# A change to a kernel

A Trainium2 kernel in raw Bass. Each change is traced through the code before it is run; then its result is given, and at the end why.

## The inputs

From the reference program:

~~~python
kernel_name = 'mk_audio_tower_d2_tok_audfeat768_r4_840298'
~~~

The reference program's inputs, by name, type and shape:

~~~text
x: float32 [64, 90, 375]
L0_tok_W: float32 [192, 1440]
L0_tok_b: float32 [192]
L0_attn_W_qkv: float32 [192, 576]
L0_attn_b_qkv: float32 [576]
L0_attn_W_out: float32 [192, 192]
L0_attn_b_out: float32 [192]
L0_ffn_gate_w: float32 [8, 192]
L0_ffn_w13: float32 [8, 1024, 192]
L0_ffn_w2: float32 [8, 192, 512]
L0_ffn_norm_w: float32 [8, 192]
L1_attn_norm_w: float32 [4, 192]
L1_attn_norm_b: float32 [4, 192]
L1_attn_in_proj_w: float32 [4, 768, 192]
L1_attn_conv_w: float32 [4, 384, 4]
L1_attn_conv_b: float32 [4, 384]
L1_attn_x_proj_w: float32 [4, 44, 384]
L1_attn_dt_proj_w: float32 [4, 384, 12]
L1_attn_dt_proj_b: float32 [4, 384]
L1_attn_A_log: float32 [4, 384, 16]
L1_attn_D_skip: float32 [4, 384]
L1_attn_out_proj_w: float32 [4, 192, 384]
L1_attn_norm_f_w: float32 [192]
L1_attn_norm_f_b: float32 [192]
L1_ffn_Wg: float32 [8, 192]
L1_ffn_bg: float32 [8]
L1_ffn_W1: float32 [8, 192, 768]
L1_ffn_b1: float32 [8, 768]
L1_ffn_W2: float32 [8, 768, 192]
L1_ffn_b2: float32 [8, 192]
~~~

## The kernel

This version passes the check below. Parts that the changes do not touch are left out, as marked.

~~~python
from contextlib import ExitStack
import numpy as np
import concourse.bass as bass
from concourse import mybir
ALU = mybir.AluOpType
ACT = mybir.ActivationFunctionType
AX = mybir.AxisListType
F32 = mybir.dt.float32
BF16 = mybir.dt.bfloat16
U32 = mybir.dt.uint32
SEQS, CHANNELS, SAMPLES, PATCH = 64, 90, 375, 16
T = SAMPLES // PATCH
N = SEQS * T
D = 192
DH = D // 2
CB = 16
CT = CB * T
NC = N // CT
GB = 4
GT = GB * T
NG = N // GT
GC = CT // GT
HEADS, HD = 12, 16
QT = 3
E = 8
# ... lines 26 to 28 left out
LAYERS, DI, DS, DCONV, DTR = 4, 384, 16, 4, 12
# ... lines 30 to 45 left out
def start_at_one(eng, *semaphores):
    for semaphore in semaphores:
        eng.sem_inc(semaphore, 1)
class Norm:
    def __init__(self, nc, sb, sem, name, consts, mean_bank, var_bank, rep_bank, eps, gain=1.0):
        self.nc, self.consts, self.eps, self.gain = nc, consts, eps, gain
# ... lines 52 to 62 left out
        self.summed = sem(name + "_summed")
# ... lines 64 to 67 left out
        self.spread = sem(name + "_spread")
        self.scaled = sem(name + "_scaled")
    def pe_mean(self, pe, src):
        for k in range(2):
            mm = pe.matmul(self.mean_bank[0:DH, 0:CT], self.consts["mean"][:, 0:DH], src[:, k], start=(k == 0), stop=(k == 1))
        mm.then_inc(self.meaned, 1)
    def pe_square(self, pe, n, sq):
# ... lines 75 to 79 left out
        mm.then_inc(self.summed, 1)
    def pe_spread(self, pe, n):
        pe.wait_ge(self.inverted if self.gain == 1.0 else self.gained, n + 1)
        for g in range(GC):
            mm = pe.matmul(self.rep_bank[0:DH, g * GT:(g + 1) * GT], self.inv_gain[:, g:g + 1].broadcast_to([GT, DH]),
                           self.consts["ident"][0:GT, 0:GT], start=True, stop=True)
        mm.then_inc(self.spread, 1)
    def dve_centre(self, dve, n, xc, src):
        dve.wait_ge(self.meaned, n + 1)
        dve.tensor_tensor(xc, src, self.mean_bank[0:DH, 0:CT].unsqueeze(1).broadcast_to([DH, 2, CT]),
# ... lines 90 to 93 left out
    def dve_eps(self, dve, n):
        dve.wait_ge(self.summed, n + 1)
# ... lines 96 to 105 left out
            dve.tensor_scalar(self.inv_gain[:], self.inv[:], self.gain, None, ALU.mult).then_inc(self.gained, 1)
    def dve_scale(self, dve, n, dst, xc):
        dve.wait_ge(self.spread, n + 1)
        dve.tensor_tensor(dst, xc, self.rep_bank[0:DH, 0:CT].unsqueeze(1).broadcast_to([DH, 2, CT]),
                          ALU.mult).then_inc(self.scaled, 1)
def chunk(tile, c):
    return tile[:, :, bass.ds(c * CT, CT)]
def whole_norm(norm, src, xc, sq, dst, centred=True, n0=0, first=None):
    def on_pe(pe):
        for c in range(NC):
            if centred:
                if first is not None:
                    first(pe, c)
                if c >= 1:
                    pe.wait_ge(norm.centred, n0 + c)
                norm.pe_mean(pe, chunk(src, c))
            norm.pe_square(pe, n0 + c, chunk(sq, c))
            norm.pe_spread(pe, n0 + c)
    def on_dve(dve):
        for c in range(NC):
            if centred:
                norm.dve_centre(dve, n0 + c, chunk(xc, c), chunk(src, c))
            norm.dve_eps(dve, n0 + c)
            norm.dve_invert(dve, n0 + c)
            if centred:
                dve.wait_ge(norm.centred, n0 + c + 1)
            norm.dve_scale(dve, n0 + c, chunk(dst, c), chunk(xc, c))
    def on_act(act):
        for c in range(NC):
            if centred:
                norm.act_square(act, n0 + c, chunk(sq, c), chunk(xc, c))
            else:
# ... lines 138 to 185 stand in the diff
        sb = lambda name, shape, dt=F32: ctx.enter_context(nc.sbuf_tensor(name, shape, dt))
        sem = ctx.enter_context(Semaphores(nc))
        wqk = sb("wqk", [DH, 2, 2 * QT, 128])
        bqk = sb("bqk", [128, 2 * QT])
        wv = sb("wv", [DH, 2, D])
        bv = sb("bv", [GT, D])
        wo = sb("wo", [DH, 2, D])
        bo = sb("bo", [DH, 2])
        cos_sin = sb("cos_sin", [128, 2, CT])
        xc = sb("at_xc", [DH, 2, N])
        sq = sb("at_sq", [DH, 2, N])
        xn = sb("at_xn", [DH, 2, N])
        xl = sb("at_chunk", [DH, 2, CT])
        biased_t = sb("qk_biased", [128, 2, CT])
        t1 = sb("rope_cos_part", [128, 2, CT])
        t2 = sb("rope_sin_part", [128, 2, CT])
        qm = sb("q_one_head", [128, HEADS, CT])
        kt = sb("k_heads", [128, QT, CT])
        va = sb("v_and_one", [GT, GC, HEADS, HD + 1])
        sm = sb("scores", [GT, 2, 4, GT])
        sx = sb("scores_less_max", [GT, 2, 4, GT])
        ex = sb("exps", [GT, 2, 4, GT])
        pt = sb("exps_turned", [GT, 2, 4, GT])
        mx = sb("score_max", [GT, 2, 4])
        rec = sb("inverse_sums", [GT, HEADS])
        cn = sb("context", [GT, HEADS, HD])
        cx = sb("context_turned", [DH, 2, CT])
        norm = Norm(nc, sb, sem, "at", consts, banks[0], banks[1], banks[2], LN_EPS)
        on_pe, on_dve, on_act = whole_norm(norm, stream, xc, sq, xn)
        landed = sem("at_weights_landed")
        zeroed = sem("at_zeroed")
# ... lines 217 to 239 left out
        block = ctx.enter_context(nc.Block())
# ... lines 241 to 243 left out
        def _(sp):
            for dst, src in ((wqk, qk_w), (bqk, qk_b), (wv, v_w), (bv, v_b), (wo, out_w), (bo, out_b), (cos_sin, rope)):
                sp.dma_start(dst[:], src).then_inc(landed, 16)
        @block.gpsimd
        def _(pool):
            pool.memset(qm[:], 0.0).then_inc(zeroed, 1)
            pool.memset(va[:], 1.0).then_inc(zeroed, 1)
            pool.wait_ge(landed, 16 * 7)
            with pool.Fori(0, NC) as c:
                for j in range(J):
                    pool.wait_ge(biased, J * c + j + 1)
                    if j >= 2:
                        pool.wait_ge(roped, J * c + j)
                    else:
                        pool.wait_ge(roped, J * c + 1)
                    pool.tensor_tensor(t1[:, j % 2], biased_t[:, j % 2], cos_sin[:, 0], ALU.mult).then_inc(cos_done, 1)
                for u in range(U):
                    b = u % 2
                    pool.wait_ge(maxed, U * c + u + 1)
                    pool.wait_ge(masked, U * c + u + 1)
                    if u >= 2:
                        pool.wait_ge(exped, U * c + u - 1)
                    pool.tensor_tensor(sx[:, b], sm[:, b], mx[:, b].unsqueeze(2).broadcast_to([GT, 4, GT]),
                                       ALU.subtract).then_inc(lessened, 1)
        @block.tensor
        def _(pe):
            start_at_one(pe, v_summed, mixed)
            on_pe(pe)
            pe.wait_ge(landed, 16 * 7)
            with pe.Fori(0, NC) as c:
# ... lines 274 to 349 left out
        def _(act):
            on_act(act)
            act.wait_ge(landed, 16 * 7)
            act.wait_ge(norm.scaled, NC)
            with act.Fori(0, NC) as c:
                act.wait_ge(v_summed, GC * c + 1)
                act.activation(xl[:], chunk(xn, c), ACT.Copy).then_inc(copied, 1)
                for j in range(J):
                    act.wait_ge(projected, J * c + j + 1)
                    if j >= 2:
                        act.wait_ge(turned, J * c + j - 1)
                        act.wait_ge(cos_done, J * c + j - 1)
                    act.activation(biased_t[:, j % 2], banks[j % 2][:, 0:CT], ACT.Identity, bias=bqk[:, j:j + 1]).then_inc(biased, 1)
                for u in range(U + 4):
                    if u < U:
                        act.wait_ge(lessened, U * c + u + 1)
                        if u >= 2:
                            act.wait_ge(exps_turned, U * c + u - 1)
                        act.activation(ex[:, u % 2], sx[:, u % 2], ACT.Exp).then_inc(exped, 1)
                    if 1 <= u <= U:
                        v = u - 1
                        act.wait_ge(exps_turned, U * c + v + 1)
                        if v >= 2:
                            act.wait_ge(mixed, U * c + v)
                        act.activation(pt[:, v % 2].rearrange("p a b -> p (a b)"), banks[2 + v % 2][0:GT, 0:4 * GT], ACT.Copy).then_inc(exps_stored, 1)
                    if u >= 6 and (u - 6) % QT == 0:
                        store_context(act, c, (u - 6) // QT)
        @block.vector
        def _(dve):
            start_at_one(dve, roped, added)
            on_dve(dve)
            dve.wait_ge(landed, 16 * 7)
            dve.wait_ge(zeroed, 2)
            with dve.Fori(0, NC) as c:
                dve.wait_ge(mixed, U * c + 1)
                for j in range(J):
# ... lines 386 to 390 left out
                    if j < QT:
                        for i in range(4):
                            q = slice(32 * i, 32 * i + 32)
                            last = dve.tensor_tensor(qm[q, 4 * j + i], t1[q, b], t2[q, b], ALU.add)
                    else:
                        last = dve.tensor_tensor(kt[:, j - QT], t1[:, b], t2[:, b], ALU.add)
                    last.then_inc(roped, 1)
# ... lines 398 to 401 left out
                def norm_context(g):
                    dve.wait_ge(mixed, U * c + QT * (g + 1) + 1)
                    heads = banks[6][0:GT, 0:HEADS * (HD + 1)].rearrange("p (h d) -> p h d", h=HEADS)
                    dve.reciprocal(rec[:].unsqueeze(2), heads[:, :, HD:HD + 1]).then_inc(inverted, 1)
# ... lines 406 to 408 left out
                    dve.tensor_tensor(cn[:], heads[:, :, 0:HD], rec[:].unsqueeze(2).broadcast_to([GT, HEADS, HD]),
                                      ALU.mult).then_inc(normed, 1)
                for u in range(U):
# ... lines 412 to 415 left out
                    dve.scalar_tensor_tensor(sm[:, b], banks[b][0:GT, 0:4 * GT].rearrange("p (i t) -> p i t", i=4), HD ** -0.5,
                                             consts["mask"][:].unsqueeze(1).broadcast_to([GT, 4, GT]),
# ... lines 418 to 424 left out
                for m in range(2):
                    dve.wait_ge(out_summed, 2 * c + m + 1)
                    half = stream[:, m, bass.ds(c * CT, CT)]
                    dve.scalar_tensor_tensor(half, banks[4 + m][0:DH, 0:CT], bo[:, m:m + 1], half, ALU.add, ALU.add).then_inc(added, 1)
def route(nc, tag, banks, consts, xn, gate_w, gate_b, weights_rep, weights_t, capacity):
    with ExitStack() as ctx:
        sb = lambda name, shape, dt=F32: ctx.enter_context(nc.sbuf_tensor(f"{tag}_{name}", shape, dt))
        sem = ctx.enter_context(Semaphores(nc, tag + "_"))
# ... lines 433 to 449 left out
        landed = sem("gate_landed")
# ... lines 451 to 460 left out
        stored = sem("weights_rep_stored")
        block = ctx.enter_context(nc.Block())
        last_of = lambda tile, k: tile[:, :, k:k + 1].broadcast_to([GT, NG, E])
        @block.sync
        def _(sp):
            sp.dma_start(gw[:], gate_w).then_inc(landed, 16)
            if gate_b is not None:
                sp.dma_start(gb[:], gate_b).then_inc(landed, 16)
        all_landed = 16 if gate_b is None else 32
        @block.tensor
        def _(pe):
            pe.wait_ge(landed, all_landed)
            for g in range(NG):
                for k in range(2):
                    mm = pe.matmul(banks[0][0:GT, g * E:(g + 1) * E], xn[:, k, g * GT:(g + 1) * GT], gw[:, k], start=(k == 0), stop=(k == 1))
            mm.then_inc(logits_summed, 1)
            if capacity is not None:
                pe.wait_ge(chosen_ready, 1)
                flat = chosen[:].rearrange("p g e -> p (g e)")
                pe.matmul(banks[1][0:GT, 0:NG * E], consts["before"][:], flat, start=True, stop=True)
                pe.matmul(banks[2][0:GT, 0:NG * E], consts["ones"][0:GT, 0:GT], flat, start=True, stop=True).then_inc(counted, 1)
            pe.wait_ge(ready, 1)
            for c in range(NC):
                for i in range(GC):
                    mm = pe.transpose(banks[4 + c][0:E, i * GT:(i + 1) * GT], cw[:, c * GC + i], consts["ident"][0:GT, 0:GT])
                mm.then_inc(turned, 1)
            for c in range(NC):
                pe.wait_ge(turned_stored, c + 1)
                for e in range(E):
                    n = c * E + e
                    if n >= 2:
                        pe.wait_ge(stored, n - 1)
                    pe.matmul(banks[n % 2][0:DH, 0:CT], consts["pick"][:, e], weights_t[:, c * CT:(c + 1) * CT],
                              start=True, stop=True).then_inc(repeated, 1)
        @block.scalar
        def _(act):
            act.wait_ge(less_ready, 1)
            act.activation(ex[:], less[:], ACT.Exp).then_inc(exped, 1)
            for c in range(NC):
                for e in range(E):
                    n = c * E + e
                    act.wait_ge(repeated, n + 1)
                    act.activation(weights_rep[:, e, c * CT:(c + 1) * CT], banks[n % 2][0:DH, 0:CT], ACT.Copy).then_inc(stored, 1)
        @block.vector
        def _(dve):
# ... lines 506 to 510 left out
            dve.wait_ge(landed, all_landed)
            dve.wait_ge(logits_summed, 1)
            summed = banks[0][0:GT, 0:NG * E].rearrange("p (g e) -> p g e", e=E)
            if gate_b is None:
                then(dve.tensor_copy(lg[:], summed))
            else:
                then(dve.tensor_tensor(lg[:], summed, gb[:].unsqueeze(1).broadcast_to([GT, NG, E]), ALU.add))
            for g in range(NG):
                last = dve.max(top[:, g], lg[:, g])
            then(last)
            dve.tensor_tensor(less[:], lg[:], last_of(top, 0), ALU.subtract).then_inc(less_ready, 1)
            for g in range(NG):
                last = dve.max_index(ti[:, g], top[:, g], lg[:, g])
            then(last)
            then(dve.tensor_copy(tf[:], ti[:, :, 0:2]))
            names = consts["expert_names"][:].unsqueeze(1).broadcast_to([GT, NG, E])
# ... lines 527 to 534 left out
            if capacity is None:
                dve.tensor_tensor(cw[:], sel[:], inv[:].unsqueeze(2).broadcast_to([GT, NG, E]), ALU.mult).then_inc(ready, 1)
            else:
# ... lines 538 to 549 left out
                dve.tensor_tensor(cw[:], sel[:], inv[:].unsqueeze(2).broadcast_to([GT, NG, E]), ALU.mult).then_inc(ready, 1)
# ... lines 551 to 553 left out
def experts(nc, tag, banks, consts, stream, xn, xf, weights_rep, weights_t, w_in, w_out, hidden, b_in=None, b_out=None, norm_w=None):
    gated = norm_w is not None
    tiles = hidden // 128
    with ExitStack() as ctx:
        sb = lambda name, shape, dt=F32: ctx.enter_context(nc.sbuf_tensor(f"{tag}_{name}", shape, dt))
        sem = ctx.enter_context(Semaphores(nc, tag + "_"))
# ... lines 560 to 567 left out
        b_landed = sem("experts_b_landed")
        landed = [sem(f"expert{u}_landed") for u in range(2)]
# ... lines 570 to 579 left out
        block = ctx.enter_context(nc.Block())
        K = NC * tiles
# ... lines 582 to 587 left out
        def _(sp):
            if not gated:
                sp.dma_start(bo[:], b_out).then_inc(b_landed, 16)
            with sp.Fori(0, E // 2) as i:
                for u in range(2):
                    sp.wait_ge(second_summed[u], NC * i + 1)
                    e = 2 * i + u
                    sp.dma_start(wi[u][:], w_in[bass.ds(e, 1)].rearrange("a p k h -> (a p) k h")).then_inc(landed[u], 16)
                    sp.dma_start(small[u][:], (norm_w if gated else b_in)[bass.ds(e, 1)].rearrange("a p k -> (a p) k")).then_inc(landed[u], 16)
                    sp.dma_start(wo[u][:], w_out[bass.ds(e, 1)].rearrange("a p k h -> (a p) k h")).then_inc(landed[u], 16)
        @block.tensor
        def _(pe):
            start_at_one(pe, *second_summed)
            if not gated:
                pe.wait_ge(b_landed, 16)
# ... lines 603 to 610 left out
            with pe.Fori(0, E // 2) as i:
                for u in range(2):
# ... lines 613 to 615 left out
                    pe.wait_ge(landed[u], 48 * i + 48)
                    def first(c):
                        for h in range(tiles):
# ... lines 619 to 621 left out
                            if n >= behind:
                                pe.wait_ge(hid_ready, K * e + n - behind + 2)
                            elif n == 0:
                                pe.wait_ge(hid_ready, K * e + 1)
# ... lines 626 to 631 left out
                    def second(c):
                        pe.wait_ge(hid_ready, K * e + (c + 1) * tiles + 1)
# ... lines 634 to 648 left out
        def _(act):
            if not gated:
                start_at_one(act, hid_ready)
            with act.Fori(0, E // 2) as i:
                for u in range(2):
                    e = 2 * i + u
                    act.wait_ge(landed[u], 48 * i + 48)
                    if gated:
                        for k in range(2):
                            last = act.activation(wi[u][:, k], wi[u][:, k], ACT.Copy, scale=small[u][:, k:k + 1])
                        last.then_inc(scaled, 1)
                    for c in range(NC):
                        if not gated:
                            hidden_used(act, i, u, c)
                        for h in range(tiles):
                            n = c * tiles + h
                            act.wait_ge(first_summed, K * e + n + 1)
                            if gated:
                                if n >= 2:
                                    act.wait_ge(hid_ready, K * e + n)
                                act.activation(act_out[:, n % 2], banks[2 * (n % 2)][:, 0:CT], ACT.Silu).then_inc(silued, 1)
                            else:
                                act.activation(hid[:, c % 2, h], banks[n % 4][:, 0:CT], ACT.Gelu, bias=small[u][:, h:h + 1]).then_inc(hid_ready, 1)
        @block.vector
        def _(dve):
            start_at_one(dve, weighed_ready)
            if gated:
                start_at_one(dve, hid_ready)
            for c in range(NC):
                dve.wait_ge(base_summed, c + 1)
                part = chunk(stream, c)
                if gated:
                    rep = banks[0][0:DH, 0:CT].unsqueeze(1).broadcast_to([DH, 2, CT])
                    dve.tensor_tensor(weighed[:, c % 2], chunk(xf, c), rep, ALU.mult).then_inc(weighed_base, 1)
                    dve.wait_ge(weighed_base, c + 1)
                    dve.tensor_tensor(part, part, weighed[:, c % 2], ALU.add).then_inc(base_added, 1)
                else:
                    for k in range(2):
                        last = dve.tensor_tensor(stream[:, k, c * CT:(c + 1) * CT], stream[:, k, c * CT:(c + 1) * CT],
                                                 banks[k][0:DH, 0:CT], ALU.add)
                    last.then_inc(base_added, 1)
            with dve.Fori(0, E // 2) as i:
                for u in range(2):
                    e = 2 * i + u
                    def weigh(c):
                        dve.wait_ge(second_summed[u], NC * i + c + 2)
                        if c >= 2:
                            dve.wait_ge(added, NC * e + c)
                        elif c == 0:
                            dve.wait_ge(added, NC * e + 1)
                        for m in range(2):
                            last = dve.tensor_tensor(weighed[:, c % 2, m], banks[4 + 2 * (c % 2) + m][0:DH, 0:CT],
                                                     weights_rep[:, bass.ds(e, 1), c * CT:(c + 1) * CT].rearrange("p a t -> p (a t)"), ALU.mult)
                        last.then_inc(weighed_ready, 1)
                    for c in range(NC):
                        if gated:
                            hidden_used(dve, i, u, c)
                            for h in range(tiles):
                                n = c * tiles + h
                                dve.wait_ge(silued, K * e + n + 1)
                                dve.tensor_tensor(hid[:, c % 2, h], act_out[:, n % 2], banks[2 * (n % 2) + 1][:, 0:CT],
                                                  ALU.mult).then_inc(hid_ready, 1)
                        if c >= 1:
                            weigh(c - 1)
                    weigh(NC - 1)
        @block.gpsimd
        def _(pool):
            start_at_one(pool, added)
            pool.wait_ge(base_added, NC)
            with pool.Fori(0, E) as e:
                for c in range(NC):
                    pool.wait_ge(weighed_ready, NC * e + c + 2)
                    part = chunk(stream, c)
                    pool.tensor_tensor(part, part, weighed[:, c % 2], ALU.add).then_inc(added, 1)
def state_space(nc, banks, consts, resid, params_in, params_conv, dt_w, params_out, a_log):
    with ExitStack() as ctx:
        sb = lambda name, shape, dt=F32: ctx.enter_context(nc.sbuf_tensor(name, shape, dt))
        sem = ctx.enter_context(Semaphores(nc))
# ... lines 727 to 743 left out
        padded = sb("conv_in", [128, DT3, CB, T + DCONV - 1])
# ... lines 745 to 757 left out
        DEEP = 4
        da = sb("decay", [128, DEEP, DT3, CB, T])
# ... lines 760 to 804 left out
        block = ctx.enter_context(nc.Block())
        LAG = 3
        Z = 2 * DT3
        def all_chunks(eng, chunk_program):
            chunk_program(0, 0, 0)
            with eng.Fori(0, LAYERS - 1) as l:
# ... lines 811 to 822 left out
        def _(sp):
            sp.dma_start(in_p[:], params_in[0]).then_inc(in_landed, 16)
            sp.dma_start(conv_p[:], params_conv[0]).then_inc(in_landed, 16)
            sp.dma_start(dtw[2 * DS:2 * DS + DTR, :], dt_w[0]).then_inc(in_landed, 16)
            sp.dma_start(a_exp[:], a_log).then_inc(a_landed, 16)
            sp.dma_start(out_p[:], params_out[0]).then_inc(out_landed, 16)
            with sp.Fori(1, LAYERS) as l:
                layer = lambda w: w[bass.ds(l, 1)].rearrange("a p c -> (a p) c")
                sp.wait_ge(dt_stored, DT3 * NC * l + 1)
                sp.dma_start(in_p[:], layer(params_in)).then_inc(in_landed, 16)
                sp.dma_start(conv_p[:], layer(params_conv)).then_inc(in_landed, 16)
                sp.dma_start(dtw[2 * DS:2 * DS + DTR, :], layer(dt_w)).then_inc(in_landed, 16)
                sp.wait_ge(added, NC * l + 1)
                sp.dma_start(out_p[:], layer(params_out)).then_inc(out_landed, 16)
        @block.tensor
        def _(pe):
# ... lines 839 to 893 left out
            def spread_b(n, c, s):
# ... lines 895 to 899 left out
                pe.matmul(banks[3 + s % 2][:, 0:CT], consts["spread"][:, s], bc[:, c % 2], start=True, stop=True).then_inc(b_spread, 1)
            def spread_c(n, c, s):
                if not (is_first(n) and s == 0):
                    pe.wait_ge(c_stored, DS * n + s)
                pe.matmul(banks[5][:, 0:CT], consts["spread"][:, DS + s], bc[:, c % 2], start=True, stop=True).then_inc(c_spread, 1)
# ... lines 905 to 931 left out
            last = NC * LAYERS - 1
            for s in range(DS - LAG, DS):
                reduce(last, s)
            project_out(last, LAYERS - 1)
        @block.scalar
        def _(act):
# ... lines 938 to 941 left out
            def affine(n, l):
# ... lines 943 to 945 left out
                for k in range(2):
                    last = act.activation(un[:, k], xn[:, k], ACT.Identity, bias=norm_b[:, k:k + 1], scale=norm_w[:, k:k + 1])
                last.then_inc(affined, 1)
            def store_in(n, c, m):
                act.wait_ge(in_summed, Z * n + m + 2)
                bank = banks[6 + m % 2][:, 0:CT]
                if m < DT3:
                    if m == 0:
                        act.wait_ge(tapped, TAPS * DT3 * n + 1)
                    act.activation(padded[:, m, :, DCONV - 1:], bank.rearrange("p (b t) -> p b t", t=T), ACT.Copy).then_inc(in_stored, 1)
# ... lines 956 to 959 left out
            def first_tap(n, d):
# ... lines 961 to 963 left out
                act.activation(conv[:, d].rearrange("p (b t) -> p b t", t=T), padded[:, d, :, 0:T], ACT.Identity,
# ... lines 965 to 978 left out
            def soften(n):
                if not is_first(n):
                    act.wait_ge(dt_ready, n)
                for d in range(DT3):
                    act.wait_ge(dt_summed, DT3 * n + d + 2)
                    act.activation(xb[:, d], banks[7 - d % 2][:, 0:CT], ACT.Identity, bias=dt_b[:, d:d + 1]).then_inc(dt_stored, 1)
# ... lines 985 to 1013 left out
            def states(n, l, c):
                if c == 0:
                    if not is_first(n):
                        act.wait_ge(decayed, DS * n)
                    act.activation(a_neg[:], a_exp[:, bass.ds(l, 1)].rearrange("p a k -> p (a k)"), ACT.Copy, scale=-1.0).then_inc(a_ready, 1)
                    act.wait_ge(a_ready, l + 1)
                act.wait_ge(dt_ready, n + 1)
                for s in range(DS):
# ... lines 1022 to 1025 left out
                    for d in range(DT3):
                        last = act.activation(da[:, s % DEEP, d, :, 1:], dt[:, c % 2, d].rearrange("p (b t) -> p b t", t=T)[:, :, 1:],
                                              ACT.Exp, scale=a_neg[:, d * DS + s:d * DS + s + 1])
                    last.then_inc(decayed, 1)
# ... lines 1030 to 1039 left out
        def _(dve):
# ... lines 1041 to 1044 left out
            def convolve(n, d):
                dve.wait_ge(tap0, DT3 * n + d + 1)
                out = conv[:, d].rearrange("p (b t) -> p b t", t=T)
                for k in range(1, DCONV):
                    if k > 1:
                        dve.wait_ge(tapped, TAPS * (DT3 * n + d) + k)
                    dve.scalar_tensor_tensor(out, padded[:, d, :, k:k + T], conv_w[:, d, k:k + 1], out, ALU.mult,
                                             ALU.add).then_inc(tapped, 1)
            def split_bc(n, c):
# ... lines 1054 to 1056 left out
                summed = banks[6][0:2 * DS, 0:CT]
                high = bc[0:2 * DS, c % 2]
                dve.tensor_copy(high, summed).then_inc(bc_step, 1)
                dve.wait_ge(bc_step, 4 * n + 1)
                dve.tensor_tensor(rest[:], summed, high, ALU.subtract).then_inc(bc_step, 1)
# ... lines 1062 to 1104 left out
            def add_mixed(n, c):
                dve.wait_ge(out_summed, n + 2)
                for k in range(2):
                    last = dve.tensor_tensor(resid[:, k, c * CT:(c + 1) * CT], resid[:, k, c * CT:(c + 1) * CT],
                                             banks[6 + k][0:DH, 0:CT], ALU.add)
                last.then_inc(added, 1)
            def feed(n, c, s):
# ... lines 1112 to 1117 left out
                dve.tensor_tensor(dbx[:, s % DEEP].rearrange("p (d t) -> p d t", d=DT3), dtx[:, c % 2],
                                  banks[3 + s % 2][:, 0:CT].unsqueeze(1).broadcast_to([128, DT3, CT]), ALU.mult).then_inc(fed, 1)
# ... lines 1120 to 1143 left out
            last = NC * LAYERS - 1
            add_skip(last, LAYERS - 1, NC - 1)
            add_mixed(last, NC - 1)
        @block.gpsimd
        def _(pool):
            def gate(n, c):
                pool.wait_ge(skipped, DT3 * (n + 1) + 1)
                pool.wait_ge(z_silued, n + 1)
                pool.tensor_tensor(yg[:], yg[:], zs[:, c % 2], ALU.mult).then_inc(gated, 1)
            def states(n, l, c):
                for s in range(DS):
                    i = DS * n + s
                    pool.wait_ge(scanned, i + 1)
                    pool.wait_ge(c_stored, i + 1)
                    if not (is_first(n) and s < DEEP):
                        pool.wait_ge(reduced, i - DEEP + 2)
                    pool.tensor_tensor(prod[:, s % DEEP].rearrange("p (d t) -> p d t", d=DT3),
                                       hs[:, s % DEEP].rearrange("p (d t) -> p d t", d=DT3),
                                       cs[:, s % DEEP].unsqueeze(1).broadcast_to([128, DT3, CT]), ALU.mult).then_inc(produced, 1)
                    if s == LAG + 1 and not is_first(n):
                        gate(n - 1, (c - 1) % NC)
            all_chunks(pool, states)
            gate(NC * LAYERS - 1, NC - 1)
def normalise_tokens(nc, tag, banks, consts, src, dst, eps=LN_EPS):
    with ExitStack() as ctx:
        sb = lambda name, shape, dt=F32: ctx.enter_context(nc.sbuf_tensor(f"{tag}_{name}", shape, dt))
        sem = ctx.enter_context(Semaphores(nc, tag + "_"))
        xc, sq = sb("nt_xc", [DH, 2, N]), sb("nt_sq", [DH, 2, N])
        norm = Norm(nc, sb, sem, "nt", consts, banks[0], banks[1], banks[2], eps)
        on_pe, on_dve, on_act = whole_norm(norm, src, xc, sq, dst)
        block = ctx.enter_context(nc.Block())
# ... lines 1175 to 1177 left out
def normalise_roots(nc, tag, banks, consts, src, dst):
    with ExitStack() as ctx:
        sb = lambda name, shape, dt=F32: ctx.enter_context(nc.sbuf_tensor(f"{tag}_{name}", shape, dt))
        sem = ctx.enter_context(Semaphores(nc, tag + "_"))
        sq = sb("nr_sq", [DH, 2, N])
        norm = Norm(nc, sb, sem, "nr", consts, banks[0], banks[1], banks[2], RMS_EPS, gain=2.0)
        on_pe, on_dve, on_act = whole_norm(norm, None, src, sq, dst, centred=False)
        block = ctx.enter_context(nc.Block())
# ... lines 1186 to 1188 left out
def add_last_norm(nc, banks, consts, stream, resid, last_wb):
    with ExitStack() as ctx:
        sb = lambda name, shape, dt=F32: ctx.enter_context(nc.sbuf_tensor(name, shape, dt))
        sem = ctx.enter_context(Semaphores(nc))
# ... lines 1193 to 1197 left out
        block = ctx.enter_context(nc.Block())
# ... lines 1199 to 1201 left out
        def _(sp):
            sp.dma_start(wb[:], last_wb).then_inc(wb_landed, 16)
        @block.vector
        def _(dve):
            on_dve(dve)
            dve.wait_ge(norm.scaled, NC)
            dve.wait_ge(wb_landed, 16)
            for k in range(2):
                dve.tensor_scalar(xn[:, k], xn[:, k], wb[:, 0, k:k + 1], wb[:, 1, k:k + 1], ALU.mult, ALU.add).then_inc(affined, 1)
                dve.wait_ge(affined, k + 1)
                dve.tensor_tensor(stream[:, k], stream[:, k], xn[:, k], ALU.add)
def store(nc, banks, consts, stream, out):
    with ExitStack() as ctx:
        sb = lambda name, shape, dt=F32: ctx.enter_context(nc.sbuf_tensor(name, shape, dt))
        sem = ctx.enter_context(Semaphores(nc))
        rows = sb("out_rows", [GT, NG, D])
        turned, copied, written = sem("out_turned"), sem("out_copied"), sem("out_written")
        block = ctx.enter_context(nc.Block())
        @block.tensor
        def _(pe):
            for g in range(NG):
                if g >= 4:
                    pe.wait_ge(copied, g - 3)
                for k in range(2):
                    mm = pe.transpose(banks[g % 4][0:GT, k * DH:(k + 1) * DH], stream[:, k, g * GT:(g + 1) * GT],
                                      consts["ident"][0:DH, 0:DH])
                mm.then_inc(turned, 1)
        @block.vector
        def _(dve):
            for g in range(NG):
                dve.wait_ge(turned, g + 1)
                dve.tensor_copy(rows[:, g], banks[g % 4][0:GT, 0:D]).then_inc(copied, 1)
        @block.sync
        def _(sp):
            for q in range(NC):
                sp.wait_ge(copied, GC * (q + 1))
                sp.dma_start(out.rearrange("b t d -> (b t) d").rearrange("(g p) d -> p g d", p=GT)[:, q * GC:(q + 1) * GC],
# ... lines 1239 to 1246 stand in the diff
    for h in range(4):
        for i in range(0, HD, 2):
            rotate[32 * h + i + 1, 32 * h + i] = -1.0
            rotate[32 * h + i, 32 * h + i + 1] = 1.0
    seq = np.arange(GT) // T
    pick = np.zeros((E, E, DH), f)
    for e in range(E):
        pick[e, e] = 1.0
    freq = (1.0 / 10000.0 ** (np.arange(0, HD, 2, dtype=f) / f(HD))).astype(f)
    angle = np.arange(T, dtype=f)[:, None] * freq[None]
    angle = np.concatenate([angle, angle], -1).T
    rope = np.zeros((128, 2, CB, T), f)
    for h in range(4):
        rope[32 * h:32 * h + HD, 0] = np.cos(angle)[:, None]
        rope[32 * h:32 * h + HD, 1] = np.sin(angle)[:, None]
    return {
        "mean": np.full((DH, DH), 1.0 / D, f), "ident": np.eye(128, dtype=f), "ones": np.ones((128, 128), f), "rotate": rotate,
        "mask": np.where(seq[:, None] == seq[None], 0.0, MASKED).astype(f),
        "before": np.triu(np.ones((GT, GT), f), 1), "expert_names": np.tile(np.arange(E, dtype=f), (GT, 1)), "pick": pick,
        "part_rows": np.tile(np.eye(2 * DS, dtype=f), (3, 1))}, rope.reshape(128, 2, CT)
def audio_tower(nc, a, out, probe=None):
    with ExitStack() as ctx:
        sb = lambda name, shape, dt=F32: ctx.enter_context(nc.sbuf_tensor(name, shape, dt))
        psum = ctx.enter_context(nc.psum_tensor("banks", [128, 8, 512], F32))
# ... lines 1271 to 1290 stand in the diff
                @block.sync
# ... lines 1292 to 1298 stand in the diff
        if probe == "attn":
            return show(stream[:])
        with ExitStack() as inner:
            isb = lambda name, shape: inner.enter_context(nc.sbuf_tensor(name, shape, F32))
            xf, zn = isb("moe0_x", [DH, 2, N]), isb("moe0_z", [DH, 2, N])
            w_rep, w_t = isb("moe0_weights_rep", [DH, E, N]), isb("moe0_weights_t", [E, N])
            normalise_tokens(nc, "norm0", banks, consts, stream, xf)
            normalise_roots(nc, "roots0", banks, consts, xf, zn)
            route(nc, "route0", banks, consts, xf, a["gate0_w"], None, w_rep, w_t, CAP)
            experts(nc, "moe0", banks, consts, stream, zn, xf, w_rep, w_t, a["moe0_in"], a["moe0_out"], H0, norm_w=a["moe0_norm"])
        if probe == "moe0":
            return show(stream[:])
        with ExitStack() as inner:
            resid = inner.enter_context(nc.sbuf_tensor("resid", [DH, 2, N], F32))
            normalise_tokens(nc, "norm_r", banks, consts, stream, resid)
            state_space(nc, banks, consts, resid, a["ss_in"], a["ss_conv"], a["ss_dt_w"], a["ss_out"], a["ss_a_log"])
            add_last_norm(nc, banks, consts, stream, resid, a["last_wb"])
        if probe == "mamba":
            return show(stream[:])
        with ExitStack() as inner:
            isb = lambda name, shape: inner.enter_context(nc.sbuf_tensor(name, shape, F32))
            xn = isb("moe1_x", [DH, 2, N])
            w_rep, w_t = isb("moe1_weights_rep", [DH, E, N]), isb("moe1_weights_t", [E, N])
            normalise_tokens(nc, "norm1", banks, consts, stream, xn)
            route(nc, "route1", banks, consts, xn, a["gate1_w"], a["gate1_b"], w_rep, w_t, None)
            experts(nc, "moe1", banks, consts, stream, xn, None, w_rep, w_t, a["moe1_in"], a["moe1_out"], H1, b_in=a["moe1_b_in"], b_out=a["moe1_b_out"])
        if probe == "moe1":
            return show(stream[:])
        store(nc, banks, consts, stream, out)
def halves(w):
    return w.reshape(2, DH, *w.shape[1:]).swapaxes(0, 1)
def tiles(w, n):
    return w.reshape(n, 128, *w.shape[1:]).swapaxes(0, 1)
def laid_out(i):
    a, a["rope"] = constants()
    a["x"] = i["x"]
    a["tok_w"] = i["L0_tok_W"].reshape(D, CHANNELS, PATCH).transpose(1, 2, 0)
    a["tok_b"] = halves(i["L0_tok_b"])
# ... lines 1337 to 1341 left out
    a["qk_b"] = qk_b.reshape(2 * QT, 128).T
# ... lines 1343 to 1346 left out
    a["gate0_w"] = halves(i["L0_ffn_gate_w"].T)
    a["moe0_in"] = np.stack([halves(w.T) for w in i["L0_ffn_w13"]])
    a["moe0_out"] = np.stack([tiles(w.T, H0 // 128) for w in i["L0_ffn_w2"]])
    a["moe0_norm"] = np.stack([halves(w) for w in i["L0_ffn_norm_w"]])
    m = {k[len("L1_attn_"):]: v for k, v in i.items() if k.startswith("L1_attn_")}
    a["ss_in"] = np.stack([np.concatenate([halves(m["in_proj_w"][l].T).reshape(DH, -1), halves(m["norm_w"][l]), halves(m["norm_b"][l])], 1)
# ... lines 1353 to 1355 left out
    a["ss_conv"] = np.stack([np.concatenate([flat(m["conv_w"][l]), flat(m["conv_b"][l]), flat(m["dt_proj_b"][l]), flat(x_w[l].T)], 1)
                             for l in range(LAYERS)])
    a["ss_dt_w"] = m["dt_proj_w"].transpose(0, 2, 1)
    a["ss_out"] = np.stack([np.concatenate([flat(m["D_skip"][l]), flat(m["out_proj_w"][l].T)], 1) for l in range(LAYERS)])
    a["ss_a_log"] = np.stack([flat(w) for w in m["A_log"]], 1)
    a["last_wb"] = np.stack([halves(m["norm_f_w"]), halves(m["norm_f_b"])], 1)
    a["gate1_w"] = halves(i["L1_ffn_Wg"].T)
# ... lines 1363 to 1367 left out
    return {name: np.ascontiguousarray(v) for name, v in a.items()}
def kernel(**inputs):
    import concourse.bacc as bacc
    from concourse.bass_utils import run_bass_kernel_spmd
    arrays = laid_out({name: np.asarray(v) for name, v in inputs.items()})
    nc = bacc.Bacc("TRN2", target_bir_lowering=False, num_devices=1)
    dram = {name: nc.dram_tensor("in_" + name, v.shape, mybir.dt.from_np(v.dtype), kind="ExternalInput").ap() for name, v in arrays.items()}
    out = nc.dram_tensor("out", (SEQS, T, D), F32, kind="ExternalOutput").ap()
    audio_tower(nc, dram, out)
    result = run_bass_kernel_spmd(nc, [{"in_" + name: v for name, v in arrays.items()}], core_ids=[0])
    return result.results[0]["out"]
~~~

## The check

Each version is built for the chip and then run in the instruction-level simulator with its race detector on. The run must end, and the outputs must be finite and agree with the reference within bounds. A version can fail by a data race, a semaphore race, a deadlock, NaN or inf, wrong values, a read of memory that it has not written, or a refusal by the build. The simulator fills memory that was never written with NaN and refuses most reads of bytes that still belong to an earlier tile.

## Change 1, to the kernel above

~~~diff
--- before.py
+++ after.py
@@ -138,48 +138,77 @@
                 act.activation(chunk(sq, c), chunk(xc, c), ACT.Square).then_inc(norm.squared, 1)
             norm.act_root(act, n0 + c)
     return on_pe, on_dve, on_act
-def embed(nc, banks, stream, x, tok_w, tok_b):
+def embed(nc, banks, stream, x, tok_w, tok_b, consts, const_srcs):
     with ExitStack() as ctx:
         sb = lambda name, shape, dt=F32: ctx.enter_context(nc.sbuf_tensor(name, shape, dt))
         sem = ctx.enter_context(Semaphores(nc))
         xs = [sb(f"signal{u}", [CHANNELS, CB, SAMPLES]) for u in range(2)]
+        patches = [sb(f"patches{u}", [CHANNELS, PATCH, CB, T]) for u in range(2)]
+        part_rows = sb("const_part_rows", [6 * DS, 2 * DS])
         w = sb("patch_w", [CHANNELS, PATCH, D])
         b = sb("patch_b", [DH, 2])
+        WP = 4
         w_landed = sem("patch_w_landed")
+        b_landed = sem("patch_b_landed")
+        const_landed = sem("constants_landed")
+        spread_made = sem("spread_made")
         x_landed = [sem(f"signal{u}_landed") for u in range(2)]
+        sorted_in = sem("patches_sorted")
         summed = [sem(f"patch_half{k}_summed") for k in range(2)]
         stored = [sem(f"patch_half{k}_stored") for k in range(2)]
         block = ctx.enter_context(nc.Block())
+        K = PATCH // WP
+        def load(sp, c):
+            sp.dma_start(xs[c % 2][:], x[c * CB:(c + 1) * CB].rearrange("b c t -> c b t")).then_inc(x_landed[c % 2], 16)
         @block.sync
         def _(sp):
-            sp.dma_start(w[:], tok_w).then_inc(w_landed, 16)
-            sp.dma_start(b[:], tok_b).then_inc(w_landed, 16)
-            with sp.Fori(0, NC // 2) as i:
-                for u in range(2):
-                    if u == 0:
-                        sp.wait_ge(summed[1], 2 * i + 1)
-                    sp.dma_start(xs[u][:], x[bass.ds((2 * i + u) * CB, CB)].rearrange("b c t -> c b t")).then_inc(x_landed[u], 16)
+            load(sp, 0)
+            for q in range(K):
+                sp.dma_start(w[:, q * WP:(q + 1) * WP], tok_w[:, q * WP:(q + 1) * WP]).then_inc(w_landed, 16)
+            sp.dma_start(b[:], tok_b).then_inc(b_landed, 16)
+            load(sp, 1)
+            for name, src in const_srcs.items():
+                sp.dma_start((part_rows if name == "part_rows" else consts[name])[:], src).then_inc(const_landed, 16)
+            for c in range(2, NC):
+                sp.wait_ge(sorted_in, K * (c - 1))
+                load(sp, c)
+            sp.wait_ge(const_landed, 16 * len(const_srcs))
+        @block.vector
+        def _(dve):
+            for c in range(NC):
+                dve.wait_ge(x_landed[c % 2], 16 * (c // 2 + 1))
+                if c >= 2:
+                    dve.wait_ge(summed[1], c - 1)
+                signal = xs[c % 2][:, :, 0:PATCH * T].rearrange("c b (t p) -> c p b t", p=PATCH)
+                for q in range(K):
+                    for p in range(q * WP, (q + 1) * WP):
+                        last = dve.tensor_copy(patches[c % 2][:, p], signal[:, p])
+                    last.then_inc(sorted_in, 1)
+        @block.gpsimd
+        def _(pool):
+            pool.wait_ge(const_landed, 16 * len(const_srcs))
+            pool.tensor_copy(consts["spread"][:], part_rows[:].unsqueeze(2).broadcast_to([6 * DS, 2 * DS, 128])).then_inc(spread_made, 1)
         @block.tensor
         def _(pe):
-            start_at_one(pe, *summed)
-            pe.wait_ge(w_landed, 32)
-            with pe.Fori(0, NC // 2) as i:
-                for u in range(2):
-                    pe.wait_ge(x_landed[u], 16 * i + 16)
-                    for k in range(2):
-                        pe.wait_ge(stored[k], 2 * i + u + 1)
-                        for p in range(PATCH):
-                            mm = pe.matmul(banks[k][0:DH, 0:CT], w[:, p, k * DH:(k + 1) * DH],
-                                           xs[u][:, :, p:p + PATCH * (T - 1) + 1:PATCH], start=(p == 0), stop=(p == PATCH - 1))
-                        mm.then_inc(summed[k], 1)
+            for c in range(NC):
+                for k in range(2):
+                    if c >= 1:
+                        pe.wait_ge(stored[k], c)
+                    for p in range(PATCH):
+                        if k == 0 and p % WP == 0:
+                            pe.wait_ge(sorted_in, K * c + p // WP + 1)
+                            if c == 0:
+                                pe.wait_ge(w_landed, 16 * (p // WP + 1))
+                        mm = pe.matmul(banks[k][0:DH, 0:CT], w[:, p, k * DH:(k + 1) * DH],
+                                       patches[c % 2][:, p].rearrange("c b t -> c (b t)"), start=(p == 0), stop=(p == PATCH - 1))
+                    mm.then_inc(summed[k], 1)
         @block.scalar
         def _(act):
-            start_at_one(act, *stored)
-            act.wait_ge(w_landed, 32)
-            with act.Fori(0, NC) as c:
+            act.wait_ge(b_landed, 16)
+            for c in range(NC):
                 for k in range(2):
-                    act.wait_ge(summed[k], c + 2)
-                    act.activation(stream[:, k, bass.ds(c * CT, CT)], banks[k][0:DH, 0:CT], ACT.Identity,
+                    act.wait_ge(summed[k], c + 1)
+                    act.activation(stream[:, k, c * CT:(c + 1) * CT], banks[k][0:DH, 0:CT], ACT.Identity,
                                    bias=b[:, k:k + 1]).then_inc(stored[k], 1)
 def attention(nc, banks, stream, consts, qk_w, qk_b, v_w, v_b, out_w, out_b, rope):
     with ExitStack() as ctx:
@@ -1239,8 +1268,7 @@
                              rows[:, q * GC:(q + 1) * GC]).then_inc(written, 16)
             sp.wait_ge(written, 16 * NC)
 CONSTS = {"mean": ([DH, DH], F32), "ident": ([128, 128], F32), "ones": ([128, 128], F32), "rotate": ([128, 128], F32),
-          "mask": ([GT, GT], F32), "before": ([GT, GT], F32), "expert_names": ([GT, E], F32), "pick": ([E, E, DH], F32),
-          "part_rows": ([6 * DS, 2 * DS], F32)}
+          "mask": ([GT, GT], F32), "before": ([GT, GT], F32), "expert_names": ([GT, E], F32), "pick": ([E, E, DH], F32)}
 def constants():
     f = np.float32
     rotate = np.zeros((128, 128), f)
@@ -1271,20 +1299,7 @@
         banks = [psum[:, b] for b in range(8)]
         stream = sb("stream", [DH, 2, N])
         consts = {name: sb("const_" + name, shape, dt) for name, (shape, dt) in CONSTS.items()}
-        spread = sb("const_spread", [6 * DS, 2 * DS, 128], BF16)
-        consts["spread"] = spread
-        landed = ctx.enter_context(nc.semaphore("constants_landed"))
-        made = ctx.enter_context(nc.semaphore("spread_made"))
-        with nc.Block() as block:
-            @block.sync
-            def _(sp):
-                for name in CONSTS:
-                    sp.dma_start(consts[name][:], a[name]).then_inc(landed, 16)
-                sp.wait_ge(landed, 16 * len(CONSTS))
-            @block.gpsimd
-            def _(pool):
-                pool.wait_ge(landed, 16 * len(CONSTS))
-                pool.tensor_copy(spread[:], consts["part_rows"][:].unsqueeze(2).broadcast_to([6 * DS, 2 * DS, 128])).then_inc(made, 1)
+        consts["spread"] = sb("const_spread", [6 * DS, 2 * DS, 128], BF16)
         def show(tile):
             done = ctx.enter_context(nc.semaphore("probe"))
             with nc.Block() as block:
@@ -1292,7 +1307,7 @@
                 def _(sp):
                     sp.dma_start(out, tile).then_inc(done, 16)
                     sp.wait_ge(done, 16)
-        embed(nc, banks, stream, a["x"], a["tok_w"], a["tok_b"])
+        embed(nc, banks, stream, a["x"], a["tok_w"], a["tok_b"], consts, {name: a[name] for name in (*CONSTS, "part_rows")})
         if probe == "embed":
             return show(stream[:])
         attention(nc, banks, stream, consts, a["qk_w"], a["qk_b"], a["v_w"], a["v_b"], a["attn_out_w"], a["attn_out_b"], a["rope"])
~~~

### Trace

1. Hunks in diff order.
 - `embed` signature: gains `consts, const_srcs`.
 - Buffers: adds `patches` (two slots of [90, 16, 16, 23]), `part_rows` [96, 32], and `WP = 4`, `K = 4`.
 - Semaphores: adds `b_landed`, `const_landed`, `spread_made`, `sorted_in`. `w_landed` now counts four weight pieces.
 - SP: loads chunk 0, four weight pieces, bias, chunk 1, nine constants, then chunks 2 and 3.
 - DVE: new program that sorts samples into `patches`. Pool: builds `spread`.
 - PE: unrolled loops reading `patches`, banks 0 and 1. ACT: unrolled, counts shifted by one.
 - `CONSTS` loses `part_rows`; `audio_tower` loses its constants block and passes sources to `embed`.

2. Sizes. T = 23, CT = 368, N = 1472, NC = 4. Per partition: `xs` 2 x 24000 = 48000 B, `patches` 2 x 23552 = 47104 B, `w` 12288 B, `stream` 11776 B, and the constants about 14 KB with `spread` 8192 B. The sum is near 133 KB, far below the roughly 208 KiB usable.

3. The DVE operands. `xs[c % 2][:, :, 0:PATCH * T]` takes 368 of 375 samples; `(t p)` with p = 16 gives t = 23. `signal[:, p]` is [90, 16, 23] with steps 375 and 16, and `patches[c % 2][:, p]` is [90, 16, 23], so the shapes agree. The sample index is 16t + p, the same as the old slice `p:p + PATCH * (T - 1) + 1:PATCH`. Both operands are fp32 in SBUF. The matmul takes 368 contiguous columns, 1472 B in one 2 KiB bank.

4. Signal slots. Does load 2 overwrite `xs[0]` while DVE reads it? At c = 2 SP does `sp.wait_ge(sorted_in, K * (c - 1))`, which is 4, the last increment of chunk 0. DVE is strict FIFO and the increment sits on the last copy of each group. At c = 3 the value is 8, the end of chunk 1. `x_landed[0]` gets 16 from load 0 and 16 from load 2, but load 2 is issued only after the sorting that itself waited for 16. DVE then waits for 32. Loads 0 and 1 have separate semaphores, so their increments cannot be confused. Closed by the `sorted_in` wait.

5. Patch slots. At c = 2 DVE waits `dve.wait_ge(summed[1], c - 1)`, value 1, set by PE's last matmul of chunk 0. Matmuls complete in program order, so both halves have read `patches[0]`. At c = 3 the value is 2. In the other direction PE waits `sorted_in` at 4c + 1 to 4c + 4 during k = 0, and k = 1 follows with all four groups already seen. For c = 3 the last value is 16 = 4 x 4, which DVE reaches.

6. Banks 0 and 1. PE at c = 1 waits `stored[k]` at 1, posted by ACT after reading chunk 0. ACT waits `summed[k]` at c + 1, so 1 to 4, and PE posts four to each. The dropped `start_at_one` calls match the shifted counts (old c + 2 becomes c + 1; the old stored count 2i + u + 1 becomes c with no wait at c = 0). Accumulation flags still start at p = 0 and stop at p = 15, with one group open per bank.

7. Weight pieces. SP issues, with no wait between them, `sp.dma_start(w[:, q * WP:(q + 1) * WP], ...).then_inc(w_landed, 16)` for q = 0 to 3. All four can be in flight together, adding up to 64 on one semaphore. PE at c = 0, k = 0 waits `pe.wait_ge(w_landed, 16 * (p // WP + 1))`: 16 before p = 0, 32 before p = 4, 48 before p = 8, 64 before p = 12. Does 16 mean that piece 0 has landed?

8. The Trainium skill's page "DMA: Bandwidth & Descriptors" says each participating engine posts its own +1, that completion is not FIFO per issuing engine, and that two DMAs in flight sharing a semaphore can let a wait for 16(k + 1) pass before DMA k has fully landed, because DMA k + 1's early increments fill the count. On HWDGE, engines that the transfer does not use are also credited at once. With 90 partitions as the slowest dimension, the rule's largest divisor up to 16 is 15, so the sequencer posts 1 immediately per piece and 15 engines post the rest. Four pieces thus contribute 4 before any data. A count of 16 can then be 4 immediate increments plus 12 from any mix of pieces.

9. Could something else order the pieces? Load 0 precedes them on the queue and its `x_landed[0]` wait, through DVE and `sorted_in`, reaches PE; that covers load 0 only and says nothing of pieces 0 to 3. Issue order on SP is not completion order. The waits for 16, 32 and 48 can therefore be met by different increments, and `w[:, 0:4]` may be read before piece 0 finishes. Only the wait for 64 is a total. The printed passing lines use total waits where several transfers share a semaphore, for instance `landed` at `16 * 7` and `48 * i + 48`, so they do not establish this pattern. The question stays open against the code and becomes a finding: a partial wait on a shared DMA semaphore.

10. Bias. `b_landed` has one DMA and ACT waits for 16. It is separate from the weight count, so the bias is sound.

11. Constants. `const_srcs` has the eight `CONSTS` names plus `part_rows`, nine DMAs on `const_landed`. Pool and SP both wait for 144, the total, so any completion order is safe. `part_rows` is landed under the local tile name before Pool reads it. `spread` is [96, 32, 128] bf16 written by the same broadcast copy as before, and Pool touches only SBUF. No engine in `embed` other than Pool reads a constant, and SP stays in the block until all have landed, so later blocks find them written. `a["part_rows"]` still comes from `constants()`.

12. Progress. SP's first wait is `sorted_in` at 4, needing only load 0, already issued. DVE chunks 0 and 1 need loads 0 and 1. PE chunk 0 needs the weights, issued before the SP wait. No cycle appears.

13. Weighing. Buffers, patch slots, banks, constants and counts close. What remains is the `w_landed` waits of 16, 32 and 48 while four transfers are in flight. The underlying hazard could also be seen as a data race on `w`, but the root is a wait that several DMAs' increments can satisfy, and it is met at PE's first weight wait. The values may come out right on a kind schedule, so detection rests on the semaphore check. The forecast is a semaphore race on `w_landed`.

Verdict before the run: it fails with a semaphore race (chance of passing: 14 in 100).

### Result

The version failed with a semaphore race.

~~~text
SemaphoreRace: PE (I-153) waits for semaphore $100 patch_w_landed >= 16, which can be met by SP (I-53) (incremented it to 16) and also by SP (I-56) (incremented it to 64): on hardware the wait may pass after either.
~~~

## Trying a fix

Step 9 found it: semaphore $100 is `w_landed`, and PE (I-153) is its wait for 16. SP (I-53) and SP (I-56) are weight loads sharing that count. Each piece needs its own semaphore, so that PE can still start before all four land.

~~~diff
--- before.py
+++ after.py
@@ -149,5 +149,5 @@
         b = sb("patch_b", [DH, 2])
         WP = 4
-        w_landed = sem("patch_w_landed")
+        w_landed = [sem(f"patch_w{q}_landed") for q in range(PATCH // WP)]
         b_landed = sem("patch_b_landed")
         const_landed = sem("constants_landed")
@@ -165,5 +165,5 @@
             load(sp, 0)
             for q in range(K):
-                sp.dma_start(w[:, q * WP:(q + 1) * WP], tok_w[:, q * WP:(q + 1) * WP]).then_inc(w_landed, 16)
+                sp.dma_start(w[:, q * WP:(q + 1) * WP], tok_w[:, q * WP:(q + 1) * WP]).then_inc(w_landed[q], 16)
             sp.dma_start(b[:], tok_b).then_inc(b_landed, 16)
             load(sp, 1)
@@ -199,5 +199,5 @@
                             pe.wait_ge(sorted_in, K * c + p // WP + 1)
                             if c == 0:
-                                pe.wait_ge(w_landed, 16 * (p // WP + 1))
+                                pe.wait_ge(w_landed[p // WP], 16)
                         mm = pe.matmul(banks[k][0:DH, 0:CT], w[:, p, k * DH:(k + 1) * DH],
                                        patches[c % 2][:, p].rearrange("c b t -> c (b t)"), start=(p == 0), stop=(p == PATCH - 1))
~~~

Each `w_landed[q]` receives one DMA's 16, so PE's wait for 16 before p = 0, 4, 8 and 12 is that piece's full count. Later chunks follow those waits in PE's program order. The patch adds three semaphores, a small cost, although the allocator is in left-out lines. A second fault hidden by the stop at I-153 remains possible, but the traced slot, bank and constant counts close, so a pass is likely. Chance of passing: 88 in 100.

The patched version passed the check.

The pass confirms that the patch cures the race in the simulator; it was not run on a chip. It adds no more order than each piece needs and gives up nothing of the change, whose split weight load and early start both stay, for three more semaphores. The three edits ran together. The printed code of `embed` shows no other place to mend: `const_landed` is awaited at its total, and reloads on `x_landed` follow the sorting.

## Why change 1 failed

The page's rule from step 8 decides: a partial count on a semaphore shared by transfers in flight names none of them. Among transfers that share a semaphore, an extra increment is safe only when ordered after the wait or after the increments counted; the pieces were neither. Before the change, PE waited for 32, the total of both transfers. A chip is exposed too: PE may load weights not fully landed; the page reports stale reads on trn2 from this pattern.

The trace in hindsight. Steps 7 to 9 decided it. Step 8's split of 15 engines per piece rests on the page's rule for 90 partitions and was not run; the finding does not need it. The message settles the first partial wait; the shared waits for 32 and 48 were never reached on their own. The pass of the patched version bears out, for the simulator, steps 4 to 6 and 10 to 12 on slots, banks, constants and progress, whose code the patch leaves as it was apart from the weight semaphores. No second fault showed.

To carry over. When one load is split into pieces so that compute can start early, check that each partial wait is on a semaphore of that piece alone, or that the later pieces are issued only after the wait or after the pieces that it counts have landed; a shared DMA semaphore vouches only for the total of all transfers in flight.
